# A change to a kernel

A Trainium2 kernel in raw Bass. Each change is traced through the code before it is run; then its result is given, and at the end why.

## The inputs

From the reference program:

~~~python
kernel_name = 'mk_seq_postln_d2_jaxref_r8_1ad02a'
~~~

The reference program's inputs, by name, type and shape:

~~~text
L0_attn_x: float32 [4, 512, 256]
L0_attn_Wq: float32 [256, 256]
L0_attn_Wk: float32 [256, 256]
L0_attn_Wv: float32 [256, 256]
L0_attn_Wo: float32 [256, 256]
L0_attn_Wb: float32 [256, 16]
L0_ffn_amp_w: float32 [256, 256]
L0_ffn_amp_b: float32 [256]
L0_ffn_ph_w: float32 [256, 256]
L0_ffn_ph_b: float32 [256]
L0_ffn_ent_w: float32 [2, 256, 1024]
L0_ffn_ent_b: float32 [2, 1024]
L0_ffn_ent_pw: float32 [2, 1024, 256]
L0_ffn_ent_pb: float32 [2, 256]
L0_ffn_path_w: float32 [2, 2, 256, 256]
L0_ffn_path_b: float32 [2, 2, 256]
L0_ffn_phase: float32 [2, 2, 256]
L0_ffn_ln3_g: float32 [2, 256]
L0_ffn_ln3_b: float32 [2, 256]
L0_ffn_ln4_g: float32 [2, 256]
L0_ffn_ln4_b: float32 [2, 256]
L1_attn_c_attn_w: float32 [288, 256]
L1_attn_c_attn_b: float32 [288]
L1_attn_c_proj_w: float32 [256, 256]
L1_attn_c_proj_b: float32 [256]
L1_ffn_Wg: float32 [256, 8]
L1_ffn_W: float32 [8, 256, 256]
L1_ffn_b: float32 [8, 256]
~~~

## The kernel

This version passes the check below. Parts that the changes do not touch are left out, as marked.

~~~python
from contextlib import ExitStack
import numpy as np
import concourse.bass as bass
from concourse import mybir
ALU = mybir.AluOpType
ACT = mybir.ActivationFunctionType
AX = mybir.AxisListType
F32 = mybir.dt.float32
BF16 = mybir.dt.bfloat16
P = 128
B, N, D, H = 4, 512, 256, 16
HD = D // H
KD = D // P
R = 32
NT = N // R
G4 = 4
NG = NT // G4
HG = H // 4
CH = 16
EPS_L2, EPS_LN = 1e-6, 1e-5
SCALE = HD ** -0.5
SLOT = 32
NGRP = B * HG
# ... lines 24 to 30 left out
    def sem(name):
        held.append(nc.alloc_semaphore(prefix + name))
        return held[-1]
    return sem
def bcast(ap, dims):
    return bass.AP(tensor=ap.tensor, offset=ap.offset, ap=[list(ap.ap[0])] + [list(d) for d in dims])
def rows_bcast(dram, offset, n):
    return bass.AP(tensor=dram.tensor, offset=dram.offset + offset, ap=[[0, P], [1, n]])
def phase_qkv(nc, g):
    with ExitStack() as ctx:
        sb = lambda n, s, d=F32: ctx.enter_context(nc.sbuf_tensor(n, s, d))
        sem = semaphores(nc, ctx, "")
        WC = 3 * D + H
        w = sb("l0_wqkvb", [P, KD, WC])
        xT = sb("l0_xT", [P, G4, KD, P])
        qk = g.QKR
        t1 = sb("rope_t1", [P, G4, 2 * D])
        t2 = sb("rope_t2", [P, G4, 2 * D])
        qp = sb("q_slot_rows", [P, G4, H, 32])
        QKT = [g.rows32k[:, 8 * 2 * D:].rearrange("p (x b i) -> p x b i", x=8, b=B), sb("q_kb_T", [P, 8, B, P])]
        cosT, sinT = sb("rope_cos", [P, NT, HD]), sb("rope_sin", [P, NT, HD])
        ss = sb("k_sumsq", [P, G4, H])
        ld_x, ld_w, ld_c = sem("x_loaded"), sem("w_loaded"), sem("consts_loaded")
# ... lines 54 to 62 stand in the diff
        block = ctx.enter_context(nc.Block())
        @block.sync
        def _(sp):
            for b in range(B):
                sp.dma_start(g.X[R * b:R * b + R, :, :], x_d[b].rearrange("(c i) d -> i c d", i=R)).then_inc(ld_x, 16)
            sp.dma_start(g.idf[:, :], g.ident_d).then_inc(ld_c, 16)
            sp.dma_start(cosT[:, :, :], g.cos_d).then_inc(ld_c, 16)
            sp.dma_start(sinT[:, :, :], g.sin_d).then_inc(ld_c, 16)
            for q in range(NG):
                sp.wait_ge(qt_sb, G4 * (q + 1))
                sp.wait_ge(kk_sb, 2 * G4 * (q + 1))
                for x, r0, n in [(0, 0, P)] + [(1, SLOT * j + HD, HD) for j in range(4)]:
                    sp.dma_start(g.heads_d[x, r0:r0 + n].rearrange("p (x b n) -> p (x b) n", x=HG, b=B)[:, :, q * P:(q + 1) * P],
# ... lines 76 to 92 stand in the diff
                    act.wait_ge(v_ps, c - G4 + 1)
                nc.scalar.copy(xT[:, c % G4, :, :], ps[:, c % 2, 0:KD * P].rearrange("p (k m) -> p k m", k=KD)).then_inc(xT_sb, 1)
            def rows(c):
                act.wait_ge(qk_ps, c + 1)
                if c >= 8 and c % G4 == 0:
                    act.wait_ge(kn_ok, c // G4 - 1)
                nc.scalar.copy(qk[:, c % 8, :], ps[:, 2 + c % 2, :]).then_inc(qk_sb, 1)
            def operands(c):
                q, o = c // G4, c % G4 * R
                act.wait_ge(op_ps, 2 * c + 2)
                nc.scalar.copy(g.KT[:, :, c, :], ps[:, 6, :].rearrange("p (g m) -> p g m", g=HG)).then_inc(kk_sb, 1)
                if q >= 2 and c % G4 == 0:
                    act.wait_ge(heads_st[q % 2], 16 * 5 * (q // 2))
                nc.scalar.copy(QKT[q % 2][:, 4:8, :, o:o + R], ps[:, 6, :].rearrange("p (x b i) -> p x b i", x=4, b=B)).then_inc(kk_sb, 1)
            for q in range(NG + 1):
                for j in range(G4):
                    if q < NG:
                        transposed(q * G4 + j)
                        rows(q * G4 + j)
                if q < NG:
# ... lines 113 to 121 left out
                if q < NG:
                    act.wait_ge(ss_ok, q + 1)
                    act.wait_ge(pad_ok, 3)
                    nc.scalar.activation(ss[:, :, :], ss[:, :, :], ACT.Sqrt, bias=g.eps[:, 1:2]).then_inc(rs_ok, 1)
        @block.vector
        def _(dve):
            nc.vector.memset(g.eps[:, 0:1], EPS_LN).then_inc(pad_ok, 1)
            nc.vector.memset(g.eps[:, 1:2], EPS_L2).then_inc(pad_ok, 1)
            nc.vector.memset(qp[:, :, :, :], 0.0).then_inc(pad_ok, 1)
# ... lines 131 to 134 left out
            def group(q):
# ... lines 136 to 143 left out
                else:
                    dve.wait_ge(rot_ok, 2 * q)
# ... lines 146 to 148 left out
                nc.vector.tensor_tensor(t1v, qv, cv, ALU.mult).then_inc(cos_ok, 1)
# ... lines 150 to 155 left out
                dve.wait_ge(sin_ok, 4 * (q + 1))
                dve.wait_ge(cos_ok, q + 1)
                nc.vector.tensor_tensor(qk[:, rs, D:], t1[:, :, D:], t2[:, :, D:], ALU.add).then_inc(rot_ok, 1)
                dve.wait_ge(rs_ok, 2 * q + 1)
                nc.vector.reciprocal(ss[:, :, :], ss[:, :, :]).then_inc(rs_ok, 1)
                dve.wait_ge(pad_ok, 3)
                if q:
                    dve.wait_ge(op_ps, 2 * q * G4 - 1)
                nc.vector.tensor_tensor(qp[:, :, :, HD:2 * HD], t1v[:, :, 0:H, :], t2[:, :, 0:D].rearrange("p c (h e) -> p c h e", e=HD), ALU.add).then_inc(rot_ok, 1)
            def q_operands(c):
                q, o = c // G4, c % G4 * R
                dve.wait_ge(op_ps, 2 * c + 1)
                if q >= 2 and c % G4 == 0:
                    dve.wait_ge(heads_st[q % 2], 16 * 5 * (q // 2))
                nc.vector.tensor_copy(QKT[q % 2][:, 0:4, :, o:o + R], ps[:, 7, :].rearrange("p (x b i) -> p x b i", x=4, b=B)).then_inc(qt_sb, 1)
            for q in range(NG + 1):
                if q < NG:
# ... lines 173 to 177 left out
                if q < NG:
                    group(q)
        @block.gpsimd
        def _(pool):
            def group(q):
# ... lines 183 to 187 left out
                if q:
                    pool.wait_ge(rot_ok, 2 * q)
                nc.gpsimd.tensor_tensor(t2[:, :, D:], qk[:, rs, D:], qk[:, rs, D:], ALU.mult).then_inc(sq_ok, 1)
                for h in (0, H):
                    if h:
                        pool.wait_ge(ss_ok, q + 1)
                    for lo, hi in ((0, 8), (8, 0)):
                        sv = bcast(sinT[:, gs, lo:lo + 8], [[HD, G4], [0, H], [1, 8]])
                        nc.gpsimd.tensor_tensor(t2v[:, :, h:h + H, lo:lo + 8], qv[:, :, h:h + H, hi:hi + 8], sv, ALU.mult).then_inc(sin_ok, 1)
                pool.wait_ge(rs_ok, 2 * q + 2)
                pool.wait_ge(rot_ok, 2 * q + 1)
# ... lines 199 to 204 left out
            for q in range(NG):
                group(q)
        @block.tensor
        def _(pe):
# ... lines 209 to 229 left out
            def operands(c):
                q, j = c // G4, c % G4
                def heads(n, src):
                    for x in range(HG):
                        last = nc.tensor.transpose(ps[:, 6 + n % 2, x * P:(x + 1) * P], src[:, 4 * x:4 * x + 4, :].rearrange("p h e -> p (h e)"), g.idf[:, :])
                    last.then_inc(op_ps, 1)
                pe.wait_ge(rot_ok, 2 * (q + 1))
# ... lines 237 to 251 left out
            for j in range(G4):
                operands((NG - 1) * G4 + j)
def phase_delta(nc, g):
    ps = g.ps
    UW = g.KT
    NV, NB2 = 3, 2 * NT
    with ExitStack() as both:
        sb = lambda n, s, d=F32: both.enter_context(nc.sbuf_tensor(n, s, d))
        VA = sb("v_new", [P, NV, H, 2 * HD])
        IS = sb("eye_and_state", [P, 2, B, 2, 2, HD])
        eye, minus, half = sb("slot_eye", [P, 2 * HD]), sb("slot_minus_one", [P, 2]), sb("half_rows", [P, 2])
        delta_blocks(nc, g, ps, UW, VA, IS, eye, minus, half)
        delta_scan(nc, g, ps, UW, VA, IS, minus, half, NV, NB2)
def delta_blocks(nc, g, ps, UW, VA, IS, eye, minus, half):
    with ExitStack() as ctx:
        sb = lambda n, s, d=F32: ctx.enter_context(nc.sbuf_tensor(n, s, d))
        sem = semaphores(nc, ctx, "")
        AT = g.AT
        L = sb("block_A", [P, CH, H, CH])
        T = sb("block_inv", [P, CH, H, CH])
        tmp = sb("update", [P, 64 * CH])
        bl, bh = sb("block_beta", [P, CH, H]), sb("block_beta_by_slot", [P, CH, H])
        ND, NQ = 3, NT // 4
        TD = [t.rearrange("p (c x h i) -> p c x h i", c=2, x=2 * B, h=H) for t in (g.rows32k[:, 0:2 * P * H], g.rows32k[:, 2 * P * H:4 * P * H],
# ... lines 276 to 282 left out
        block = ctx.enter_context(nc.Block())
        def diagonal(copy, c, b):
            r = slice(R * b, R * b + R)
            src = ps[r, 4 * (c % 2):4 * (c % 2) + 4, :].rearrange("p j (q m) -> p j q m", q=HG)[:, :, :, R * b:R * b + R].rearrange("p j q (f m) -> p j q f m", f=2)
            return copy(AT[r, c, :, :, :, :].rearrange("p f j q m -> p j q f m"), src)
        def uw_rows(copy, c):
            return copy(UW[:, :, c, :], ps[:, c % 4, :].rearrange("p (q m) -> p q m", q=HG))
        def load_blocks(eng, q, hf):
            eng.wait_ge(gram_st[q], 16)
            for b in range(B):
                p0 = 2 * NT * b + 8 * q + hf
                src = bass.AP(tensor=g.gram_d.tensor, offset=((R * b + CH * hf) * NT + 4 * q) * 2 * CH * H + hf * CH * H,
                              ap=[[2 * CH * H, 4], [NT * 2 * CH * H, CH], [1, CH * H]])
                eng.dma_start(L[p0:p0 + 7:2, :, :, :].rearrange("p j h i -> p j (h i)"), src).then_inc(l_ok, 16)
        def load_inverse(eng, n, hf):
            if n < ND:
                eng.wait_ge(td_zero, 1 if n < 2 else 2)
            else:
                eng.wait_ge(uw_ps, 2 * (n - ND) + 2)
            eng.wait_ge(inv_st, 16)
            for b in range(B):
                r0, p0 = R * b + CH * hf, 2 * NT * b + 4 * n + hf
                src = bass.AP(tensor=g.inv_d.tensor, offset=p0 * CH * CH * H, ap=[[CH * H, CH], [2 * CH * CH * H, 2], [1, CH * H]])
                eng.dma_start(TD[n % ND][r0:r0 + CH, :, 2 * b + hf, :, :].rearrange("p c h i -> p c (h i)"), src).then_inc(td_ld[n % ND], 16)
        @block.tensor
        def _(pe):
            for c in range(NT):
                if c >= 2:
                    for i in range(2):
                        pe.wait_ge(at_ok[i], 2 * (c - 1))
                for gq in range(HG):
                    for j in range(4):
                        kt = g.KT[SLOT * j:SLOT * j + HD, gq, c, :]
                        last = nc.tensor.matmul(ps[:, 4 * (c % 2) + j, gq * P:(gq + 1) * P], kt, kt, start=True, stop=True)
                last.then_inc(gram_ps, 1)
            for i in range(2):
                pe.wait_ge(at_ok[i], 2 * NT)
            for c in range(NT):
                n = c // 2
                if c % 2 == 0:
                    pe.wait_ge(td_ld[n % ND], 16 * 8 * (n // ND + 1))
                if c >= 4:
                    pe.wait_ge(uw_ok[c % 2], c // 2 - 1)
                for gq in range(HG):
                    for j in range(4):
                        last = nc.tensor.matmul(ps[SLOT * j:SLOT * j + SLOT, c % 4, gq * P:(gq + 1) * P], g.VK[:, c, 4 * gq + j, :],
                                                TD[n % ND][:, c % 2, :, HG * j + gq, :], start=True, stop=True)
                last.then_inc(uw_ps, 1)
        @block.vector
        def _(dve):
            for c in range(NT):
                dve.wait_ge(gram_ps, c + 1)
                for b in range(2):
                    diagonal(nc.vector.tensor_copy, c, b).then_inc(at_ok[0], 1)
            dve.wait_ge(l_ok, 16 * 2 * B * NQ)
            dve.wait_ge(bh_ok, 1)
            for j in range(0, CH, 4):
                lj = L[:, j:j + 4, :, j + 1:].rearrange("p j h i -> p (j h) i")
                nc.vector.tensor_tensor(lj, lj, bcast(bh[:, j:j + 4, :], [[1, 4 * H], [0, CH - 1 - j]]), ALU.mult).then_inc(la_ok, 1)
            dve.wait_ge(t_init, CH + 1)
            for j in range(CH - 1):
                n_m, n_i = j + 1, CH - 1 - j
                t = bcast(tmp[:, :], [[H * n_i, n_m], [n_i, H], [1, n_i]])
                a = bcast(L[:, j, :, j + 1:], [[0, n_m], [CH, H], [1, n_i]])
                tj = bcast(T[:, 0:1, :, j:j + 1], [[H * CH, n_m], [CH, H], [0, n_i]])
                ti = T[:, 0:n_m, :, j + 1:]
                if j == 0:
                    dve.wait_ge(la_ok, CH // 4)
                if j:
                    dve.wait_ge(t_step, 2 * j)
                nc.vector.tensor_tensor(t, a, tj, ALU.mult).then_inc(t_step, 1)
                dve.wait_ge(t_step, 2 * j + 1)
                nc.vector.tensor_tensor(ti, ti, t, ALU.subtract).then_inc(t_step, 1)
            for c in range(0, NT, 2):
                dve.wait_ge(uw_ps, c + 1)
                uw_rows(nc.vector.tensor_copy, c).then_inc(uw_ok[0], 1)
        @block.scalar
        def _(act):
            for c in range(NT):
                act.wait_ge(gram_ps, c + 1)
                for b in range(2, B):
                    diagonal(nc.scalar.copy, c, b).then_inc(at_ok[1], 1)
                if c % 4 == 3 and c > 3:
                    load_blocks(act, c // 4 - 1, 1)
            load_blocks(act, NQ - 1, 1)
            for n in range(ND):
                load_inverse(act, n, 1)
            for c in range(1, NT, 2):
                act.wait_ge(uw_ps, c + 1)
                uw_rows(nc.scalar.copy, c).then_inc(uw_ok[1], 1)
                if c // 2 + ND < NT // 2:
                    load_inverse(act, c // 2 + ND, 1)
        @block.gpsimd
        def _(pool):
            nc.gpsimd.memset(T[:, :, :, :], 0.0).then_inc(t_init, 1)
            pool.wait_ge(t_init, 1)
            for m in range(CH):
                nc.gpsimd.memset(T[:, m, :, m], 1.0).then_inc(t_init, 1)
            pool.wait_ge(bl_ok, 16 * 2 * B)
            nc.gpsimd.tensor_copy(bh[:, :, :].rearrange("p i (j q) -> p i j q", j=4), bl[:, :, :].rearrange("p i (q j) -> p i j q", j=4)).then_inc(bh_ok, 1)
            nc.gpsimd.memset(VA[:, :, :, :], 1.0).then_inc(start_ok, 1)
            pool.wait_ge(ld, 48)
            for f in range(2):
                for q in range(2):
                    nc.gpsimd.tensor_copy(IS[:, f, :, :, q, :], bcast(eye[:, :], [[0, B], [HD, 2], [1, HD]])).then_inc(start_ok, 1)
            pool.wait_ge(l_ok, 16 * 2 * B * NQ)
            nc.gpsimd.memset(g.rows32k[:, :], 0.0).then_inc(td_zero, 1)
            pool.wait_ge(t_step, 2 * (CH - 1))
            nc.gpsimd.memset(L[:, :, :, :], 0.0).then_inc(td_zero, 1)
        @block.sync
        def _(sp):
            sp.wait_ge(g.beta_st, 16)
            for b in range(B):
                for hf in range(2):
                    src = bass.AP(tensor=g.beta_d.tensor, offset=(R * b + CH * hf) * NT * H, ap=[[H, NT], [NT * H, CH], [1, H]])
                    p0 = 2 * NT * b + hf
                    sp.dma_start(bl[p0:p0 + 2 * NT - 1:2, :, :], src).then_inc(bl_ok, 16)
            sp.dma_start(eye[:, :], g.chain_d[:, 0:2 * HD]).then_inc(ld, 16)
            sp.dma_start(minus[:, :], g.chain_d[:, 2 * HD:2 * HD + 2]).then_inc(ld, 16)
            sp.dma_start(half[:, :], g.chain_d[:, 2 * HD + 2:2 * HD + 4]).then_inc(ld, 16)
            for q in range(NQ):
                for i in range(2):
                    sp.wait_ge(at_ok[i], 8 * (q + 1))
                sp.dma_start(g.gram_d[:, 4 * q:4 * q + 4, :], AT[:, 4 * q:4 * q + 4, :, :, :, :].rearrange("p c f j q m -> p c (f j q m)")).then_inc(gram_st[q], 16)
                if q:
                    load_blocks(sp, q - 1, 0)
            load_blocks(sp, NQ - 1, 0)
            sp.wait_ge(t_step, 2 * (CH - 1))
            sp.dma_start(g.inv_d[:, :], T[:, :, :, :].rearrange("p m h i -> p (m h i)")).then_inc(inv_st, 16)
            for n in range(NT // 2):
                load_inverse(sp, n, 0)
            sp.wait_ge(ld, 48)
# ... lines 415 to 421 stand in the diff
        va_out = [sem(f"v_new_stored{i}") for i in range(NV)]
        block = ctx.enter_context(nc.Block())
        VO = 2 * 2 * HD
        @block.tensor
        def _(pe):
            for s in range(NB2):
                c = s // 2
                for f in range(2):
                    if s:
                        pe.wait_ge(is_ok[f], 2 * s)
                    for q in range(2):
                        for x in range(2):
                            for b in range(B):
# ... lines 435 to 437 left out
                if s + 1 < NB2:
                    for f in range(2):
                        pe.wait_ge(vn_ok[f], s + 1)
                        for q in range(2):
                            for x in range(2):
                                h0 = 4 * (2 * f + q) + 2 * x
                                for b in range(B):
# ... lines 445 to 449 left out
        def _(dve):
            for s in range(1, NB2):
                for f in range(2):
                    if s > 1:
                        dve.wait_ge(is_ok[f], 2 * s - 2)
                    dve.wait_ge(su_ps[f], s)
                    for j in range(2):
                        st = IS[:, f, :, j, :, :].rearrange("p b q e -> p b (q e)")
                        nc.vector.scalar_tensor_tensor(out=st, in0=ps[:, 4 * f:4 * f + 4, 2 * HD * j:2 * HD * (j + 1)], scalar=minus[:, j:j + 1], in1=st,
                                                       op0=ALU.mult, op1=ALU.add).then_inc(is_ok[f], 1)
        @block.scalar
        def _(act):
            for s in range(NB2):
                for f in range(2):
                    act.wait_ge(vn_ps[f], s + 1)
                    if s >= NV:
                        act.wait_ge(va_out[s % NV], 16 * B * (s // NV))
# ... lines 467 to 476 stand in the diff
            for s in range(NB2):
                c, hf = s // 2, s % 2
                for f in range(2):
                    sp.wait_ge(vn_ok[f], s + 1)
                for b in range(B):
                    i0, r0 = R * (c % 4) + CH * hf, R * b + CH * hf
                    sp.dma_start(g.VN[i0:i0 + CH, b, c // 4, :], VA[r0:r0 + CH, s % NV, :, :].rearrange("p h e -> p (h e)")).then_inc(va_out[s % NV], 16)
            for i in range(NV):
                sp.wait_ge(va_out[i], 16 * B * len(range(i, NB2, NV)))
            sp.wait_ge(mask_ld, 16)
KEYS = [[(0, 0)], [(1, 512), (3, 896)], [(2, 1024)]]
SPAN = [(0, 512), (512, 512), (1024, 256)]
ROWS = [[(3, 0)], [(1, 0)], [(1, 0)], [(3, 0)], [(2, 0), (0, 384)], [(2, 0), (0, 384)]]
UNITS = 6
PTW = 1280
PV_AT = {1: [(0, 0)], 2: [(1, 512)], 3: [(2, 1024)], 4: [(3, 896)]}
def row_units(G, k):
    n = (G + 1, k + 3) if k < 3 else (G + 2, k - 3)
    return [n] if 0 <= n[0] < NGRP else []
ROW_ORDER = []
for _G in range(-2, NGRP):
    for _k in range(UNITS):
        ROW_ORDER += row_units(_G, _k)
        if _k == 4 and 0 <= _G + 1 < NGRP:
            ROW_ORDER.append((_G + 1, UNITS))
# ... lines 502 to 509 stand in the diff
        sem = semaphores(nc, ctx, f"{name}_")
        ps = g.ps
        PT = sb("probs", [P, 2, 4, PTW])
        QM = sb("q_and_max", [P, 2, N])
        mx = sb("neg_max_rows", [P, 2, 4, P])
        junk = sb("masked_scores", [P, 2, 2, N], BF16)
        zero_ok, row_ps, row_ok = sem("max_rows_zeroed"), sem("score_rows_psum"), sem("row_unit_done")
        e_ps, x_ok, p_ok, pv_ok, ot_sb = (sem("scoresT_psum"), sem("exponentials"), sem("masked_probs"), sem("pv_done"), sem("out_group_sbuf"))
        block = ctx.enter_context(nc.Block())
        PV_BANK = 3
        def e_bank(G, u, i):
            return (2 * UNITS * G + 2 * u + i) % 3
# ... lines 522 to 524 left out
        def _(sp):
            if streamed:
                for b in range(g.NS, B):
                    sp.wait_ge(e_ps, 2 * UNITS * HG * (b - g.NS + 1))
                    load_heads(sp, g, b)
        @block.tensor
        def _(pe):
            def scoresT(G, u, i, part):
                b, gq, j = G // HG, G % HG, 2 * (u % 2) + i
# ... lines 534 to 537 left out
                    if u == 0 and i == 0:
                        pe.wait_ge(row_ok, ROW_AT[G, UNITS] + 1)
                kb, o = KEYS[u // 2][part]
                o -= SPAN[u // 2][0]
                w = N - kb * P
                r = slice(SLOT * j, SLOT * j + SLOT)
                mm = nc.tensor.matmul(ps[:, e_bank(G, u, i), o:o + w], KT(b, gq)[r, kb * P:(kb + 1) * P], QM[r, G % 2, kb * P:N], start=True, stop=True)
                if part == len(KEYS[u // 2]) - 1:
                    mm.then_inc(e_ps, 1)
            def rows(G, u, i, part):
                b, gq, j = G // HG, G % HG, 2 * (u % 2) + i
                if part == 0 and i == 0:
# ... lines 550 to 556 stand in the diff
                mm = nc.tensor.matmul(ps[:, row_bank(G, u, i), o:o + w], QT(b, gq)[r, t * P:(t + 1) * P], KT(b, gq)[r, 0:w], start=True, stop=True)
                if part == len(ROWS[u]) - 1 and i == 1:
                    mm.then_inc(row_ps, 1)
            def maxT(G):
                pe.wait_ge(row_ok, max(ROW_AT[G, UNITS] - 1, ROW_AT[G, UNITS - 1] + 1))
                for t in range(4):
                    last = nc.tensor.transpose(ps[:, row_bank(G, UNITS, 0), t * P:(t + 1) * P], mx[:, G % 2, t, :], g.idf[:, :])
                last.then_inc(row_ps, 1)
            def pv(G, kb, o):
                b, gq = G // HG, G % HG
                if kb == 0:
                    pe.wait_ge(p_ok, 2 * UNITS * (G + 1))
                    if G:
                        pe.wait_ge(ot_sb, G)
                w = N - kb * P
                for j in range(4):
                    last = nc.tensor.matmul(ps[SLOT * j:SLOT * j + SLOT, PV_BANK, kb * P:N], va(b, kb, 4 * gq + j), PT[:, G % 2, j, o:o + w], start=(kb == 0), stop=(kb == 3))
# ... lines 574 to 593 left out
        def _(dve):
            nc.vector.memset(mx[:, :, :, :], 0.0).then_inc(zero_ok, 1)
            dve.wait_ge(zero_ok, 1)
            for n, (G, u) in enumerate(ROW_ORDER):
                b, gq = G // HG, G % HG
                dve.wait_ge(row_ps, n + 1)
                if u < UNITS:
                    h0 = 2 * (u % 2)
                    for t, o in ROWS[u]:
                        w = (t + 1) * P
                        for i in range(2):
                            out = mx[:, G % 2, t, SLOT * (h0 + i) + max_row:SLOT * (h0 + i) + max_row + 1]
                            last = nc.vector.tensor_tensor_reduce(out=junk[:, ROW_AT[G, u] % 2, i, o:o + w], in0=ps[:, row_bank(G, u, i), o:o + w], in1=g.maskq[:, N - w:N], scale=-1.0,
                                                                  scalar=3.0e38, op0=ALU.add, op1=ALU.min, accum_out=out)
                    last.then_inc(row_ok, 1)
                else:
                    if G >= 2:
                        dve.wait_ge(e_ps, 2 * UNITS * (G - 1))
                    nc.vector.tensor_tensor(QM[:, G % 2, :], QT(b, gq), ps[:, row_bank(G, UNITS, 0), :], ALU.add).then_inc(row_ok, 1)
        @block.scalar
        def _(act):
            def out_group(G):
                b, gq = G // HG, G % HG
                act.wait_ge(pv_ok, G + 1)
                nc.scalar.copy(OT[:, gq, :, R * b:R * b + R], ps[:, PV_BANK, :].rearrange("p (c i) -> p c i", c=NT)).then_inc(ot_sb, 1)
            for G in range(NGRP):
                for u in range(UNITS):
                    for i in range(2):
                        act.wait_ge(e_ps, 2 * UNITS * G + 2 * u + i + 1)
                        if u == 0 and i == 0 and G >= 2:
                            act.wait_ge(pv_ok, G - 1)
                        o, w = SPAN[u // 2]
                        nc.scalar.activation(PT[:, G % 2, 2 * (u % 2) + i, o:o + w], ps[:, e_bank(G, u, i), 0:w], ACT.Exp, scale=SCALE).then_inc(x_ok, 1)
                    if u == 5 and G:
                        out_group(G - 1)
            out_group(NGRP - 1)
        @block.gpsimd
        def _(pool):
            for G in range(NGRP):
                for u in range(UNITS):
                    for part, (kb, o) in enumerate(KEYS[u // 2]):
                        if part == 0:
                            pool.wait_ge(x_ok, 2 * UNITS * G + 2 * u + 2)
                        d = PT[:, G % 2, 2 * (u % 2):2 * (u % 2) + 2, o:o + P]
                        last = nc.gpsimd.affine_select(out=d, in_=d, pattern=[[0, 2], [1, P]], compare_op=ALU.is_ge, fill=0.0, base=0, channel_multiplier=-1)
                    last.then_inc(p_ok, 2)
class LayerNorm:
    def __init__(self, nc, ctx, name, eps):
        self.nc = nc
        sb = lambda n, s: ctx.enter_context(nc.sbuf_tensor(f"{name}_{n}", s, F32))
        sem = semaphores(nc, ctx, f"{name}_")
# ... lines 645 to 677 left out
def phase_out_proj(nc, g, name, OT, load_w, bias):
    with ExitStack() as ctx:
        sb = lambda n, s, d=F32: ctx.enter_context(nc.sbuf_tensor(f"{name}_{n}", s, d))
        sem = semaphores(nc, ctx, f"{name}_")
        ps = g.ps
        rec = sb("inv_sum", [P, 2, H])
        on = sb("heads", [P, 2, D])
# ... lines 685 to 690 left out
        block = ctx.enter_context(nc.Block())
        @block.sync
        def _(sp):
            load_w(sp, w_ld)
        @block.tensor
        def _(pe):
            def rows(c):
                if c >= 2:
                    pe.wait_ge(on_ok, c - 1)
                for q in range(HG):
# ... lines 701 to 757 left out
        def _(act):
            for c in range(NT):
                act.wait_ge(t_ps, c + 1)
                if c >= 2:
                    act.wait_ge(y_ps, c - 1)
                nc.scalar.copy(onT[:, c % 2, :, :], ps[:, 2 + c % 2, 0:KD * P].rearrange("p (k m) -> p k m", k=KD)).then_inc(t_sb, 1)
                if c >= 3:
                    ln.std(act, c - 3)
            for c in range(NT - 3, NT):
                ln.std(act, c)
        @block.gpsimd
        def _(pool):
            if bias is not None:
                for c in range(NT):
                    nc.gpsimd.tensor_tensor(g.X[:, c, :], g.X[:, c, :], bias[:, :], ALU.add).then_inc(b_ok, 1)
def alloc_ffn_weights(nc, g, ctx):
    F4 = 4 * D
    sb = lambda n, s: ctx.enter_context(nc.sbuf_tensor(f"wt_{n}", s, F32))
# ... lines 776 to 796 left out
def phase_weights(nc, g):
    F4 = 4 * D
    KF = F4 // P
    with ExitStack() as ctx:
        sb = lambda n, s, d=F32: ctx.enter_context(nc.sbuf_tensor(f"wt_{n}", s, d))
        sem = semaphores(nc, ctx, f"wt_")
# ... lines 803 to 806 left out
        mod_st, sin_ok, tp, te, wp, we = (sem("modulation"), sem("sines"), sem("transposed"), sem("evacuated"), sem("product"), sem("product_out"))
        block = ctx.enter_context(nc.Block())
        @block.sync
        def _(sp):
            load_l1_qkv(sp, g)
        NLD = 8 + 6 + 10
        @block.vector
        def _(dve):
# ... lines 815 to 833 left out
            dve.wait_ge(sin_ok, 1)
# ... lines 835 to 850 left out
        def _(act):
            act.wait_ge(mod_st, 9)
            nc.scalar.activation(ph[:, :, :], ph[:, :, :], ACT.Sin).then_inc(sin_ok, 1)
            for i in range(2 * KF + 1):
                act.wait_ge(tp, i + 1)
                if i < 2 * KF:
                    l, k = i // KF, i % KF
                    nc.scalar.copy(ewT[:, l, k, :], ps[:, i % 4, 0:D]).then_inc(te, 1)
                else:
                    nc.scalar.copy(ebT[:, :], ps[:, i % 4, 0:2 * KF]).then_inc(te, 1)
# ... lines 861 to 884 left out
def phase_ffn(nc, g):
    with ExitStack() as ctx:
        sb = lambda n, s, d=F32: ctx.enter_context(nc.sbuf_tensor(f"ffn_{n}", s, d))
        sem = semaphores(nc, ctx, f"ffn_")
# ... lines 889 to 901 left out
        block = ctx.enter_context(nc.Block())
# ... lines 903 to 942 left out
        def _(act):
# ... lines 944 to 955 left out
            for q in range(NG):
# ... lines 957 to 961 left out
            for q in range(NG):
# ... lines 963 to 977 left out
        def _(dve):
# ... lines 979 to 982 left out
            for q in range(NG):
# ... lines 984 to 1021 left out
        def _(pool):
            for q in range(NG):
# ... lines 1024 to 1050 left out
def load_l1_qkv(sp, g):
# ... lines 1052 to 1060 left out
    for j in range(4):
        for x in range(HG + 1):
            o = HD * (4 * x + j) if x < HG else D
            sp.dma_start(g.qk_bias[SLOT * j:SLOT * j + HD, x:x + 1], bass.AP(tensor=cb.tensor, offset=o, ap=[[1, HD], [1, 1]])).then_inc(g.l1_ld, 16)
    sp.dma_start(g.v_bias[:, :], rows_bcast(cb, D + HD, HD)).then_inc(g.l1_ld, 16)
    sp.dma_start(g.cpb[:, :], rows_bcast(d["L1_attn_c_proj_b"], 0, D)).then_inc(g.l1_ld, 16)
L1_LOADS = 5 + 4 * (HG + 1) + 2
def phase_l1_qkv(nc, g):
    with ExitStack() as ctx:
        sb = lambda n, s, d=F32: ctx.enter_context(nc.sbuf_tensor(f"l1q_{n}", s, d))
        sem = semaphores(nc, ctx, f"l1q_")
        ps = g.ps
        ca, cp, vb = g.ca, g.cp, g.v_bias
        wq, wv = sb("c_attn_slotsT", [P, KD, HG + 1, 4, SLOT]), sb("c_attn_vT", [P, KD, HD])
        xT = sb("xT", [P, KD, B, N])
        ld = g.l1_ld
        pad_ok, w_ps, w_sb, t_ps, t_sb, q_ps, q_sb, v_ps, v_ok, one = (
            sem("slots_zeroed"), sem("wT_psum"), sem("wT_sbuf"), sem("xT_psum"), sem("xT_sbuf"), sem("qT_psum"), sem("qT_sbuf"), sem("v_psum"), sem("v_ok"), sem("ones"))
        block = ctx.enter_context(nc.Block())
        NU = (HG + 1) * B
        @block.tensor
        def _(pe):
# ... lines 1083 to 1099 left out
            for b in range(B):
# ... lines 1101 to 1105 left out
            for u in range(NU):
                b, x = u // (HG + 1), u % (HG + 1)
# ... lines 1108 to 1113 left out
        def _(act):
            act.wait_ge(pad_ok, 1)
            for j in range(5):
                act.wait_ge(w_ps, j + 1)
                src = ps[:, j % 2, 0:KD * P].rearrange("p (k m) -> p k m", k=KD)
                if j < 2:
                    nc.scalar.copy(wq[:, :, 2 * j:2 * j + 2, :, 0:HD].rearrange("p k x j e -> p k (x j) e"), src.rearrange("p k (h e) -> p k h e", e=HD)).then_inc(w_sb, 1)
                elif j == 2:
                    nc.scalar.copy(wq[:, :, HG, :, 0:HD], bass.AP(tensor=src.tensor, offset=src.offset, ap=[list(src.ap[0]), [P, KD], [0, 4], [1, HD]]))
                    nc.scalar.copy(wv[:, :, :], src[:, :, HD:2 * HD]).then_inc(w_sb, 2)
                else:
                    nc.scalar.copy(g.cpT[:, :, (j - 3) * P:(j - 2) * P], src).then_inc(w_sb, 1)
            for c in range(NT):
                act.wait_ge(t_ps, c + 1)
                nc.scalar.copy(xT[:, :, :, c * R:(c + 1) * R], ps[:, 2 + c % 2, 0:KD * P].rearrange("p (k b i) -> p k b i", k=KD, b=B)).then_inc(t_sb, 1)
            for u in range(NU):
                b, x = u // (HG + 1), u % (HG + 1)
                act.wait_ge(q_ps, u + 1)
                dst = g.QT1[:, x, b, :] if x < HG else g.KT1[:, b, :]
                nc.scalar.activation(dst, ps[:, 4 + u % 2, :], ACT.Identity, bias=g.qk_bias[:, x:x + 1]).then_inc(q_sb, 1)
        @block.vector
        def _(dve):
            nc.vector.memset(wq[:, :, :, :, :], 0.0).then_inc(pad_ok, 1)
            nc.vector.memset(g.VA1[:, :, :], 1.0).then_inc(one, 1)
            dve.wait_ge(one, 1)
            dve.wait_ge(v_ps, 1)
            nc.vector.tensor_tensor(g.VA1[:, :, 0:HD], ps[:, 6, 0:16 * HD].rearrange("p (t e) -> p t e", e=HD), bcast(vb[:, :], [[0, 16], [1, HD]]), ALU.add).then_inc(v_ok, 1)
def phase_moe(nc, g):
    with ExitStack() as ctx:
        sb = lambda n, s, d=F32: ctx.enter_context(nc.sbuf_tensor(f"moe_{n}", s, d))
        sem = semaphores(nc, ctx, f"moe_")
# ... lines 1145 to 1158 left out
        block = ctx.enter_context(nc.Block())
# ... lines 1160 to 1163 left out
        def _(sp):
            for c in range(NT):
                sp.wait_ge(ln.y_ok, c + 1)
                for b in range(B):
                    sp.dma_start(g.out[b, c * R:(c + 1) * R, :], g.X[R * b:R * b + R, c, :]).then_inc(st, 16)
            sp.wait_ge(st, 16 * B * NT)
        @block.tensor
        def _(pe):
# ... lines 1172 to 1202 left out
            for q in range(NG):
# ... lines 1204 to 1208 left out
            pe.wait_ge(ct_sb, NG)
# ... lines 1210 to 1214 left out
        def _(act):
            for c in range(NT):
                act.wait_ge(t_ps, c + 1)
                nc.scalar.copy(xT[:, c, :, :], ps[:, c % 2, 0:KD * P].rearrange("p (k m) -> p k m", k=KD)).then_inc(t_sb, 1)
            act.wait_ge(gt, 3)
            nc.scalar.activation(pr[:, :, :], lg[:, :, :], ACT.Exp).then_inc(ex_ok, 1)
            for q in range(NG):
                act.wait_ge(ct_ps, q + 1)
                nc.scalar.copy(cT[:, q * G4:(q + 1) * G4, :], ps[0:E, q % 2, :].rearrange("p (c m) -> p c m", c=G4)).then_inc(ct_sb, 1)
            for c in range(NT):
                ln.std(act, c)
        @block.gpsimd
        def _(pool):
            for e in range(E):
                nc.gpsimd.memset(order[:, e:e + 1], float(E - e)).then_inc(or_ok, 1)
# ... lines 1230 to 1272 left out
                add(c)
                ln.mean_var(dve, c)
                if c:
                    normalize(c - 1)
            normalize(NT - 1)
def program(nc, g, upto=99):
    with ExitStack() as ctx:
        sb = lambda n, s, d=F32: ctx.enter_context(nc.sbuf_tensor(n, s, d))
        g.ps = ctx.enter_context(nc.psum_tensor("psum", [P, 8, 512], F32))
        g.out_stored = ctx.enter_context(nc.semaphore("output_stored"))
        g.X = sb("x_rows", [P, NT, D])
        g.idf = sb("identity", [P, P])
# ... lines 1285 to 1290 stand in the diff
        rows32k = g.rows32k = sb("rows_32k", [P, NT * 2 * D])
        g.QKR = rows32k[:, :].rearrange("p (c n) -> p c n", c=NT)
        g.AT = rows32k[:, :].rearrange("p (c f j q m) -> p c f j q m", c=NT, f=2, j=4, q=HG)
        g.VN = rows32k[:, :].rearrange("p (b k n) -> p b k n", b=B, k=4)
        with ExitStack() as c2:
            sb2 = lambda n, s, d=F32: c2.enter_context(nc.sbuf_tensor(n, s, d))
            g.VK = sb2("v_and_k_rows", [P, NT, H, 2 * HD])
            g.KBP = sb2("kb_slot_rows", [P, NT, H, SLOT])
            g.KT = sb2("kT", [P, HG, NT, P])
            g.beta = sb2("beta", [P, NT, H])
            phase_qkv(nc, g)
            if upto <= 1:
                return
            phase_delta(nc, g)
# ... lines 1305 to 1307 left out
        g.qk_bias, g.v_bias = sb("qk_bias", [P, HG + 1]), sb("v_bias", [P, HD])
        g.l1_ld, g.ffn_ld, g.phase_ld = (ctx.enter_context(nc.semaphore(n)) for n in ("l1_params_loaded", "ffn_params_loaded", "ffn_phase_loaded"))
        with ExitStack() as c2:
            OT = c2.enter_context(nc.sbuf_tensor("l0_heads_out", [P, HG, NT, P], F32))
            with g.ring:
                phase_attention(nc, g, "l0", OT, lambda b, gq: g.QS[:, b % g.NS, gq, :], lambda b, gq: g.KS[:, b % g.NS, gq, :], True, 0,
                                lambda b, kb, h: g.VN[:, b, kb, 32 * h:32 * h + 32])
            sb2 = lambda n, s, d=F32: c2.enter_context(nc.sbuf_tensor(n, s, d))
# ... lines 1316 to 1335 left out
        g.we_ld = ctx.enter_context(nc.semaphore("expert_weights_loaded"))
        with ExitStack() as c2:
            sb2 = lambda n, s, d=F32: c2.enter_context(nc.sbuf_tensor(n, s, d))
            OT = sb2("l1_heads_out", [P, HG, NT, P])
            g.cpT, g.VA1 = sb2("c_projT", [P, KD, D]), sb2("v1_rows", [P, B * 4, 2 * HD])
            with ExitStack() as c3:
                g.QT1 = c3.enter_context(nc.sbuf_tensor("l1_q_heads", [P, HG, B, N], F32, side="right"))
                g.KT1 = c3.enter_context(nc.sbuf_tensor("l1_k_heads", [P, B, N], F32, side="right"))
# ... lines 1344 to 1357 left out
def consts():
    low = np.float32(-3e38)
    q, k = np.arange(P)[:, None], np.arange(P)[None, :]
    slot, slot_head = np.arange(P)[:, None] % SLOT, np.arange(P)[:, None] // SLOT
    col, head = np.arange(2 * HD)[None, :] % HD, np.arange(2 * HD)[None, :] // HD
    inv = (1.0 / (np.float32(10000.0) ** (np.arange(0, HD, 2, dtype=np.float32) / np.float32(HD)))).astype(np.float32)
    th = (np.arange(N, dtype=np.float32)[:, None] * inv).astype(np.float32)
    cos, sin = np.cos(th), np.sin(th)
    lay = lambda a: np.ascontiguousarray(np.tile(a.reshape(NT, R, HD).transpose(1, 0, 2), (B, 1, 1)), dtype=np.float32)
    return {
        "ident": np.eye(P, dtype=np.float32),
        "maskq": np.concatenate([np.zeros((P, N - P), np.float32), np.where(k > q, low, np.float32(0))], 1),
        "chain": np.concatenate([np.where((slot < HD) & (slot_head % 2 == head) & (slot == col), 1, 0), np.where((slot_head % 2 == np.arange(2)[None, :]) & (slot >= HD), -1, 0),
                                 np.arange(P)[:, None] % R // CH == np.arange(2)[None, :]], 1).astype(np.float32),
        "ones": np.ones((1, N), np.float32),
        "slot_one": np.tile((np.arange(P)[:, None] % SLOT == HD) & (np.arange(HG + 1)[None, :] == HG), 1).astype(np.float32),
# ... lines 1374 to 1379 left out
def build(nc, arrays, upto=99):
# ... lines 1381 to 1384 left out
    g.ident_d, g.maskq_d, g.slot_one_d, g.chain_d, g.ones_d, g.cos_d, g.sin_d = (d[n] for n in ("ident", "maskq", "slot_one", "chain", "ones", "cos", "sin"))
    g.out = nc.dram_tensor("out_0_dram", (B, N, D), F32, kind="ExternalOutput").ap()
    scratch = lambda n, s, t: nc.dram_tensor(n, s, t, kind="Internal").ap()
    g.heads_d = scratch("heads_scratch", (2, P, HG * B * N), F32)
# ... lines 1389 to 1400 left out
~~~

## The check

Each version is built for the chip and then run in the instruction-level simulator with its race detector on. The run must end, and the outputs must be finite and agree with the reference within bounds. A version can fail by a data race, a semaphore race, a deadlock, NaN or inf, wrong values, a read of memory that it has not written, or a refusal by the build. The simulator fills memory that was never written with NaN and refuses most reads of bytes that still belong to an earlier tile.

## Change 1, to the kernel above

~~~diff
--- before.py
+++ after.py
@@ -54,9 +54,9 @@
         xT_ps, xT_sb = sem("xT_in_psum"), sem("xT_in_sbuf")
         qk_ps, v_ps, qk_sb, v_sb = sem("qk_in_psum"), sem("v_in_psum"), sem("qk_in_sbuf"), sem("v_in_sbuf")
         bexp, beta_ok = sem("beta_exp"), sem("beta_steps")
-        pad_ok, ones_st, cos_ok, sin_ok, rot_ok = sem("pads_filled"), sem("ones_rows_stored"), sem("cos_product"), sem("sin_product"), sem("rotated")
+        pad_ok, cos_ok, sin_ok, rot_ok = sem("pads_filled"), sem("cos_product"), sem("sin_product"), sem("rotated")
         sq_ok, ss_ok, rs_ok, kn_ok, kb_ok, kr_ok = (sem("k_squared"), sem("k_sums"), sem("k_rsqrt"), sem("kn_rows"), sem("kb_slot_rows"), sem("k_rows"))
-        heads_st = [sem(f"heads_stored{i}") for i in range(2)]
+        heads_st = g.heads_st
         op_ps, kk_sb, qt_sb = sem("operandT_psum"), sem("kT_and_kbT_sbuf"), sem("qT_sbuf")
         ps = g.ps
         x_d = g.x_in
@@ -76,17 +76,11 @@
                                  QKT[q % 2][r0:r0 + n, 4 * x:4 * x + 4, :, :].rearrange("p x b n -> p (x b) n")).then_inc(heads_st[q % 2], 16)
             sp.wait_ge(beta_ok, 2 * NG)
             sp.dma_start(g.beta_d, g.beta[:, :, :].rearrange("p c h -> p (c h)")).then_inc(g.beta_st, 16)
-            for i in range(2):
-                sp.wait_ge(heads_st[i], 16 * 5 * NG // 2)
-            sp.wait_ge(ones_st, 16 * 4)
         @block.scalar
         def _(act):
             for j, wd in enumerate((g.Wq, g.Wk, g.Wv)):
                 act.dma_start(w[:, :, j * D:(j + 1) * D], wd.rearrange("(k p) n -> p k n", p=P)).then_inc(ld_w, 16)
             act.dma_start(w[:, :, 3 * D:], g.Wb.rearrange("(k p) n -> p k n", p=P)).then_inc(ld_w, 16)
-            for j in range(4):
-                ones = bass.AP(tensor=g.ones_d.tensor, offset=0, ap=[[0, HD], [0, HG * B], [1, N]])
-                act.dma_start(g.heads_d[1, SLOT * j:SLOT * j + HD].rearrange("p (x n) -> p x n", n=N), ones).then_inc(ones_st, 16)
             def transposed(c):
                 act.wait_ge(xT_ps, c + 1)
                 if c >= G4:
@@ -415,7 +409,7 @@
 def delta_scan(nc, g, ps, UW, VA, IS, minus, half, NV, NB2):
     with ExitStack() as ctx:
         sem = semaphores(nc, ctx, "")
-        mask_ld = sem("mask_loaded")
+        mask_ld, ones_ok = sem("mask_loaded"), sem("ones_rows")
         g.maskq = g.forever.enter_context(nc.sbuf_tensor("mask_q_rows", [P, N], F32, side="right"))
         g.QS, g.KS = (g.ring.enter_context(nc.sbuf_tensor(n, [P, g.NS, HG, N], F32, side="right")) for n in ("q_heads", "kb_heads"))
         is_ok, vn_ps, vn_ok, su_ps = ([sem(f"{n}{f}") for f in range(2)] for n in ("eye_and_state", "v_new_psum", "v_new_rows", "state_psum"))
@@ -467,10 +461,15 @@
                     nc.scalar.activation(VA[:, s % NV, 8 * f:8 * f + 8, 0:HD].rearrange("p (q x j) e -> p q x j e", q=2, x=2),
                                          ps[:, 4 * f:4 * f + 2, VO:2 * VO].rearrange("p x (q j e) -> p q x j e", q=2, j=2), ACT.Copy,
                                          scale=half[:, s % 2:s % 2 + 1]).then_inc(vn_ok[f], 1)
-                if s == 24:
-                    load_heads(act, g, 0)
-            for b in range(1, g.NS):
-                load_heads(act, g, b)
+        @block.gpsimd
+        def _(pool):
+            nc.gpsimd.memset(g.KS[:, :, :, :], 1.0).then_inc(ones_ok, 1)
+            for i in range(2):
+                pool.wait_ge(g.heads_st[i], 16 * 5 * NG // 2)
+            pool.wait_ge(ones_ok, 1)
+            for b in range(g.NS):
+                pool.wait_ge(vn_ok[1], (25, NB2 - 1, NB2)[b])
+                load_heads(pool, g, b)
         @block.sync
         def _(sp):
             sp.dma_start(g.maskq[:, :], g.maskq_d).then_inc(mask_ld, 16)
@@ -502,8 +501,8 @@
 ROW_AT = {n: i for i, n in enumerate(ROW_ORDER)}
 def load_heads(eng, g, b):
     s = b % g.NS
-    for x, dst in ((0, g.QS), (1, g.KS)):
-        eng.dma_start(dst[:, s, :, :], g.heads_d[x].rearrange("p (x b n) -> p x b n", x=HG, b=B)[:, :, b, :]).then_inc(g.heads_ld[s], 16)
+    for x, dst, r0, n in [(0, g.QS, 0, P)] + [(1, g.KS, SLOT * j + HD, HD) for j in range(4)]:
+        eng.dma_start(dst[r0:r0 + n, s, :, :], g.heads_d[x, r0:r0 + n].rearrange("p (x b n) -> p x b n", x=HG, b=B)[:, :, b, :]).then_inc(g.heads_ld[s], 16)
 def phase_attention(nc, g, name, OT, QT, KT, streamed, max_row, va):
     with ExitStack() as ctx:
         sb = lambda n, s, d=F32: ctx.enter_context(nc.sbuf_tensor(f"{name}_{n}", s, d))
@@ -550,7 +549,7 @@
                     if ROW_AT[G, u] >= 2:
                         pe.wait_ge(row_ok, ROW_AT[G, u] - 1)
                     if streamed and u == 0 and gq == 0:
-                        pe.wait_ge(g.heads_ld[b % g.NS], 16 * 2 * (b // g.NS + 1))
+                        pe.wait_ge(g.heads_ld[b % g.NS], 16 * 5 * (b // g.NS + 1))
                 t, o = ROWS[u][part]
                 w = (t + 1) * P
                 r = slice(SLOT * j, SLOT * j + SLOT)
@@ -1285,6 +1284,7 @@
         g.forever = ctx
         g.eps = sb("epsilons", [P, 2])
         g.NS = 3
+        g.heads_st = [ctx.enter_context(nc.semaphore(f"heads_stored{i}")) for i in range(2)]
         g.beta_st = ctx.enter_context(nc.semaphore("beta_stored"))
         g.heads_ld = [ctx.enter_context(nc.semaphore(f"heads_loaded{i}")) for i in range(g.NS)]
         g.ring = ExitStack()
~~~

### Trace

1. The hunks in order.
 - Hunk 1: drops semaphore `ones_st` and makes `heads_st` an alias of `g.heads_st`.
 - Hunk 2: removes the closing waits of sync in `phase_qkv` (`heads_st[i]` at 16 * 5 * NG // 2 = 160, `ones_st` at 64) and the four DMAs of ones into `heads_d[1]`.
 - Hunk 3: adds semaphore `ones_ok` in `delta_scan`.
 - Hunk 4: removes `load_heads` from the scalar queue. It adds a gpsimd program that memsets all of `g.KS` to 1.0, waits on `g.heads_st`, `ones_ok` and `vn_ok[1]`, and loads b = 0..2.
 - Hunk 5: `load_heads` now issues one DMA for Q and four for K, on rows SLOT*j+16 .. +31.
 - Hunk 6: the PE wait becomes 16 * 5 * (b // NS + 1).
 - Hunk 7: allocates two `heads_stored` semaphores at program level.

2. Hunks 1 and 7, names and counts. Each q issues 1 + 4 = 5 stores with `.then_inc(heads_st[q % 2], 16)`. With NT = 16 and NG = 4, semaphore 0 gets q = 0 and 2, so 160, and semaphore 1 gets q = 1 and 3, so 160. The new wait of gpsimd, `16 * 5 * NG // 2`, equals 160. The semaphores are created in `program` before `phase_qkv` runs, so the alias exists. No printed line adds another increment. The counts close.

3. Hunks 2, 4 and 5, the ones rows. Is an unwritten row of `heads_d[1]` now read? The stores for x = 1 write rows 16..31 of each slot. The new `load_heads` reads for x = 1 only `SLOT * j + HD`, n = HD, the same rows. For x = 0 it reads 128 rows, and the store `(0, 0, P)` writes 128. Rows 0..15 of each slot in `KS` come from `memset(g.KS[:, :, :, :], 1.0)`, which covers every slot s. The reload of b = 3 into s = 0 touches only rows 16..31 of K, so the ones survive. No unwritten bytes are read.

4. Hunk 4, memset against the loads. The memset increments `ones_ok`, and `pool.wait_ge(ones_ok, 1)` stands before the first DMA into `KS`. The overlapping writes are ordered. The memset has an SBUF target, which gpsimd can write. The DMAs do not transpose, so the gpsimd queue may carry them.

5. Hunk 4, can gpsimd hang? The thresholds on `vn_ok[1]` are 25, 31 and 32. The scalar loop runs s = 0..31 and increments `vn_ok[1]` once per s, ending at 32. The scalar engine no longer issues loads there and depends on nothing from gpsimd in the printed lines. The index b runs 0..2 over a tuple of three. This ends.

6. Hunks 5 and 6, count on `heads_ld`. Five DMAs of 16 give 80 per load. For b = 0, 1, 2 the PE waits for 16 * 5 * 1 = 80. For b = 3 it waits on semaphore 0 for 160, which is the gpsimd load plus the sync reload. The first load need not be awaited by sync itself, since its wait `e_ps >= 2*UNITS*HG*1 = 48` follows PE work on batch 0, which waited for 80. So the increments of the two loads do not mix, and the old ring data has been read before the reload.

7. Hunk 2, the removed waits of sync. What did they protect besides the DRAM data? Each store reads `QKT[q % 2]`. `QKT[0]` is `g.rows32k[:, 8 * 2 * D:]`, columns 4096..8191. `QKT[1]` is the phase-local tensor `q_kb_T`. The remaining waits on these stores within `phase_qkv` are `if q >= 2 and c % G4 == 0: act.wait_ge(heads_st[q % 2], 16 * 5 * (q // 2))` and its twin on vector. At q = 2 they ask `heads_st[0]` for 80 (the q = 0 stores), and at q = 3 they ask `heads_st[1]` for 80 (the q = 1 stores). The stores of q = 2 and q = 3 are awaited nowhere else in the phase. Sync issues them after `qt_sb` reaches 12 and 16 and `kk_sb` reaches 24 and 32, issues the beta store, and its program ends.

8. Who next writes `rows32k` above column 4096? In `delta_blocks`, `AT = g.AT` is the view of the same tensor with 512 columns per c, so c = 8..15 occupy 4096..8191, exactly `QKT[0]`. The writers are `diagonal(nc.vector.tensor_copy, c, b)` after `dve.wait_ge(gram_ps, c + 1)`, and `diagonal(nc.scalar.copy, c, b)` with the same wait. At c = 8 the chain is: matmuls of c = 8 from `g.KT`, with `at_ok[i]` >= 14, then `gram_ps` = 9. `KT` was written in the previous phase by the scalar copies. No link in that chain contains `heads_st[0]` reaching 160. The first wait for 160 is in `delta_scan`, the next stage, after these writes.

9. Could another wait stand in for it? Sync in `delta_blocks` starts with `sp.wait_ge(g.beta_st, 16)`, a later DMA of the same queue. It does not gate the vector diagonal copies at c = 8 and 9, which wait only for `gram_ps`. It would also prove nothing about the stores: the Trainium skill's page "DMA: Bandwidth & Descriptors" says that completion is not FIFO per issuing engine and that the ordering an author has is the full completion count. The end of the block can order the engines' own instructions, but the data of a DMA is shown landed by its semaphore. Would the block's end wait for DMA queues by itself? Its implementation is not printed. The code ends other phases with explicit waits such as `sp.wait_ge(va_out[i], ...)`, `sp.wait_ge(mask_ld, 16)` and `sp.wait_ge(ld, 48)`, which fits an end that does not cover DMAs. The one store left open before, beta, reads `g.beta`, which outlives the phase.

10. The second buffer. `q_kb_T` is freed when `phase_qkv` leaves its stack. Packing in the order of the code: w 6272 B, xT 4096, t1, t2 and qp 8192 each, so `q_kb_T` starts 34944 B above the phase base and ends at 51328. In the delta phase, from the same base, `v_new` 6144, `eye_and_state` 2048 and the small ones 144 give 8336. L reaches 24720 and T reaches 41104. T overlaps `q_kb_T` in about 6 KB, small padding aside. `nc.gpsimd.memset(T[:, :, :, :], 0.0)` is the first gpsimd instruction and waits for nothing, while the q = 3 stores may still be reading. This layout assumes stack packing; the overlap in step 8 needs no such assumption.

11. Weighing. The ones rows, counts, ring reload and termination close. The fault is the lost ordering between the last `heads_d` stores and the reuse of their source buffers: T's memset against the q = 3 stores, met first, and the vector `AT` copies at c = 8 and 9 against the q = 2 stores. The missing edge exists on every schedule, so a race detector should report it before any value is compared. If the timing happened to be kind the values would be right, which makes wrong values a lesser possibility. The forecast is a data race on SBUF. The remaining doubt is whether the unseen end of the block covers outstanding DMAs.

Verdict before the run: it fails with a data race (chance of passing: 9 in 100).

### Result

The version failed with a data race.

~~~text
RaceCondition: Single-core race (core 0)
WRITE(block_inv) without proper synchronization with prior op READ(q_kb_T) that updates heads_stored1 to 96, but this WRITE only waited on heads_stored1 >= 80. The prior op is SDMA packets on HWDGE queue of SP (qSPDynamicHW) engines 0,1,2,3,4,5,6,7,8,9,10,11,12,13,14,15 (#22 on engine 0).
Prior Instruction I-82 :  SP DMACopy wait:S[kT_and_kbT_sbuf]>=32 out=[dt.float32@heads_scratch_set+384:[[512, 2048], [1, 1], [1, 128]]] in=[dt.float32@q_kb_T_set:[[4096, 128], [128, 16], [1, 128]]] queue=qSPDynamicHW mode=Copy oob_is_err=True cce_op=AluOpType.bypass single_packet=False ant_dge_precooked=False  update:S[heads_stored1]+=16
Current Instruction I-1678 :  PL Memset out=[dt.float32@block_inv_set:[[4096, 128], [1, 4096]]] mode=Const constant=0  update:S[inv_init]++1
~~~

## Trying a fix

Steps 7 and 10 found this: I-82 is the x = 0 store of q = 3, raising `heads_stored1` from 80 to 96, and I-1678 is the `T` memset. `phase_qkv` must await both semaphores at 160, which also orders the `AT` copies of step 8.

~~~diff
--- before.py
+++ after.py
@@ -77,4 +77,6 @@
             sp.wait_ge(beta_ok, 2 * NG)
             sp.dma_start(g.beta_d, g.beta[:, :, :].rearrange("p c h -> p (c h)")).then_inc(g.beta_st, 16)
+            for i in range(2):
+                sp.wait_ge(heads_st[i], 16 * 5 * NG // 2)
         @block.scalar
         def _(act):
~~~

Each semaphore receives ten increments of 16, so both waits for 160 can end, and sync reaches the end of the block only after all reads of `QKT` have finished. The passing version used the same waits. No space or semaphore is added. The remaining risk is a fault hidden behind this one in the gpsimd memset and loads of `delta_scan`, whose counts and ranges close in the printed lines. Chance of passing: 90 in 100.

The patched version stopped with an error in the simulator.

~~~text
RuntimeError: Attempt to update semaphore #104 heads_loaded0 but it's being used by a software dma
~~~

### A second try, on top of the first

The race on `block_inv` is gone, so the first cause held; a second fault that it hid now shows. `load_heads(pool, g, b)` issues five software DMAs on `heads_ld[0]` for b = 0. In `phase_attention` sync issues `load_heads(sp, g, b)` for b = 3, and 3 % 3 = 0 gives the same semaphore from a hardware queue. The message names `heads_loaded0` but no instruction, so this pairing is the likely update refused. The move of the loads to gpsimd set it off. The semaphore needs one kind of DMA for all ten increments. Scalar, which issued the loads before the change, supplies it: gpsimd keeps the memset, and scalar waits for `ones_ok` before loading. The `heads_st` waits of gpsimd go, since sync now awaits 160 in `phase_qkv`.

~~~diff
--- before.py
+++ after.py
@@ -464,13 +464,12 @@
                                          ps[:, 4 * f:4 * f + 2, VO:2 * VO].rearrange("p x (q j e) -> p q x j e", q=2, j=2), ACT.Copy,
                                          scale=half[:, s % 2:s % 2 + 1]).then_inc(vn_ok[f], 1)
+                if s == 24:
+                    act.wait_ge(ones_ok, 1)
+                    load_heads(act, g, 0)
+            for b in range(1, g.NS):
+                load_heads(act, g, b)
         @block.gpsimd
         def _(pool):
             nc.gpsimd.memset(g.KS[:, :, :, :], 1.0).then_inc(ones_ok, 1)
-            for i in range(2):
-                pool.wait_ge(g.heads_st[i], 16 * 5 * NG // 2)
-            pool.wait_ge(ones_ok, 1)
-            for b in range(g.NS):
-                pool.wait_ge(vn_ok[1], (25, NB2 - 1, NB2)[b])
-                load_heads(pool, g, b)
         @block.sync
         def _(sp):
~~~

All loads on `heads_ld` now come from scalar and sync, as in the passing version, and each still adds 5 * 16 = 80. The memset waits for nothing, so the scalar wait ends, and it orders the ones before every load. The stores are awaited in `phase_qkv`. The ones rows are no longer read from DRAM, as the change intended. What remains is some doubt whether the refused update was this pairing. Chance of passing: 92 in 100.

The patched version passed the check.

The pass confirms that the two patches together suffice; the patched version was not run on a chip. They cure both faults and order nothing beyond what the kernel before the change did, apart from the wait for `ones_ok`, which the new memset needs. Given up are the later waits on the stores and the loads from gpsimd; the memset of ones stays. Waits for 160 ahead of every writer that reuses the two source buffers, the `T` memset and the `AT` copies among them, would also mend the race. That the sync reload was the refused update stays likely.

## Why change 1 failed

The rule is that the block's end does not cover outstanding hardware DMAs such as those from sync; the race report shows it for the SP queue. The Trainium skill's page "DMA: Bandwidth & Descriptors" adds that only the full semaphore increment shows the data has moved. Before the change, sync's closing waits in `phase_qkv` protected the reuse of both source buffers. On a chip, zeros could reach `heads_d` if the memset overtakes the store; not run.

The second rule is that a semaphore in use by software DMAs takes no updates from elsewhere: the simulator refuses them. DMAs from gpsimd are software ones and those from sync are hardware ones, so the likely refused update is the sync reload on the semaphore that the gpsimd load had used.

The trace in hindsight. The forecast was right for the right cause. Steps 7 and 10 decided it; the layout sums recount (41104 - 34944 = 6160 bytes), and the message confirms that the buffers overlap.

Step 9 is false in "It would also prove nothing about the stores". The page says a semaphore increment lands after every earlier write from its SDMA engine. The reported store ran on engines 0 to 15; if the beta store also used 16, likely though `beta_d`'s shape is unprinted, its full count covers them. Gpsimd before the `T` memset and vector before its copies at c = 8 and 9 lack that wait, so the finding stands.

The result settles step 9's doubt about the block's end. Step 8's second race was never reported by itself; the patched version orders it too. Step 6 counts the increments on `heads_ld[0]` rightly but overlooks that "the gpsimd load plus the sync reload" are two kinds of DMA on one semaphore. For the same reason step 11 is likely false where it says that the ring reload closes. The run of the first try stopped with an error on that semaphore, and the patched version passed with the loads back on scalar.

To carry over. When a closing wait on DMA stores is moved to a later phase, find every writer that reuses the stores' source buffers, freed or aliased, and check that each one is ordered after the full final count, not just the destination's readers. When a DMA moves to another queue, check which other queues update its semaphore.
